# A change to a kernel

A Trainium2 kernel in raw Bass. Each change is traced through the code before it is run; then its result is given, and at the end why.

## The inputs

From the reference program:

~~~python
kernel_name = 'mk_recurrent_d2_jaxref_r8_bc4d9f'
~~~

The reference program's inputs, by name, type and shape:

~~~text
L0_attn_x: float32 [16, 256, 128]
L0_attn_gamma: float32 [128]
L0_attn_w_q: float32 [128, 1024]
L0_attn_w_kv: float32 [128, 2048]
L0_attn_null_kv: float32 [16, 4, 64]
L0_attn_q_scale: float32 [64]
L0_attn_k_scale: float32 [64]
L0_attn_w_out: float32 [1024, 128]
L0_ffn_gate_W: float32 [128, 8]
L0_ffn_gate_b: float32 [8]
L0_ffn_W1: float32 [8, 128, 512]
L0_ffn_b1: float32 [8, 512]
L0_ffn_W2: float32 [8, 512, 128]
L0_ffn_b2: float32 [8, 128]
L1_attn_Wq: float32 [128, 128]
L1_attn_Wk: float32 [128, 128]
L1_attn_Wv: float32 [128, 128]
L1_attn_Wfc: float32 [128, 128]
L1_attn_bfc: float32 [128]
L1_attn_gamma: float32 [128]
L1_attn_beta: float32 [128]
L1_ffn_Wg: float32 [128, 8]
L1_ffn_W1: float32 [8, 128, 512]
L1_ffn_b1: float32 [8, 512]
L1_ffn_W2: float32 [8, 512, 128]
L1_ffn_b2: float32 [8, 128]
~~~

## The kernel

This version passes the check below. Parts that the changes do not touch are left out, as marked.

~~~python
import concourse.bass as bass
from concourse import mybir
from contextlib import ExitStack
F32, I32 = mybir.dt.float32, mybir.dt.int32
ACT, ALU, AX = mybir.ActivationFunctionType, mybir.AluOpType, mybir.AxisListType
NB, N, D = 16, 256, 128
P = 128
T = NB * N
NT = T // P
H, DH = 16, 64
HC = H // 2
NNULL = 2
E, DFF = 8, 512
FC = DFF // P
# ... lines 15 to 23 left out
PERIOD = ((4, 11), (4, 27))
# ... lines 25 to 35 left out
EPS = 1e-5
# ... lines 37 to 40 left out
ROW = D + 1
# ... lines 42 to 45 left out
C_ID, C_TRI, C_NB, C_M1, C_W8, C_RS, C_THR, C_JJ = 0, 128, 256, 320, 576, 584, 840, 841
C_END = C_JJ + (NBLK1 + 1)
NPAIR = H // 2
NU, NQ = 12, 8
# ... lines 50 to 63 left out
    if isinstance(b, int) and b >= FB + 2:
        extra = {(1, 1): ("xt", "wt"), (3, 1): ("lg", "fold")}.get((g, part))
    return ring_uses(g, part, more) + ([(extra[b == FB + 2], max(b - FB - 3, 0), 0)] if extra else [])
# ... lines 67 to 73 stand in the diff
for _b in range(NB):
    for _u in step_order(_b):
        RING_AT[_b, _u] = RING_START + len(RING_AT)
RING_ALL = RING_START + len(RING_AT)
UNITS = [(0, 0), (0, 1), (0, 2), (0, 3), (1, 0), (1, 1), (1, 2), (1, 3), (0, 4), (0, 5), (1, 4), (1, 5)]
def block_kernel(nc, a):
# ... lines 80 to 85 left out
    with ctx:
# ... lines 87 to 90 left out
        bank = [ctx.enter_context(nc.psum_tensor(f"bank{i}", [P, 512], F32)) for i in range(8)]
        RING, SBANK, TBANK, MISC, OB = bank[0:2], bank[2:4], bank[4:6], bank[6], bank[7]
        const = sb("const", [P, C_END])
        ident, tri = const[:, C_ID:C_ID + P], const[:, C_TRI:C_TRI + P]
        nbias = const[:, C_NB:C_NB + 64]
        mask1 = const[:, C_M1:C_M1 + 256]
        ones = sb("ones", [P, P])
        fill = sb("fill", [P, FILL])
        pidx = sb("pidx", [P, 1])
        XN = sb("XN", [P, NT, ROW])
        RA = sb("RA", [P, NT * D])
        RS_ = sb("RS_", [P, NT, D])
        small = sb("small", [P, 640])
        qscale, gamma0, gamma1, beta1 = (small[:, i:i + 1] for i in range(4))
        kscale = small[:, 4:5]
        gateb = small[:, 8:16]
        wn = small[:, 16:48]
        bfc = small[:, 48:176]
        MV = small[:, 176:240].rearrange("p (n s) -> p n s", s=2)
        VE, RSTD, T1, T2 = (small[:, 240 + 32 * i:272 + 32 * i] for i in range(4))
        G1W, G2W = small[:, 368:400], small[:, 400:432]
        MSK = small[:, 336:432]
        ST6 = small[:, 432:624].rearrange("p (n s) -> p n s", s=6)
        gw1, gw0 = small[:, 624:632], small[:, 632:640]
# ... lines 115 to 123 left out
        raw = take(2 * 4 * 512).rearrange("p (t n) -> p t n", t=2)
        sq = take(2 * 512).rearrange("p (i n) -> p i n", i=2)
        spare = take(1600)
        qT = take(2 * HC * N).rearrange("p (i c n) -> p i c n", i=2, c=HC)
        kT = take(2 * HC * N).rearrange("p (i c n) -> p i c n", i=2, c=HC)
        alibi = take(H * N).rearrange("p (h n) -> p h n", h=H)
        wqkv = take(3 * H * DH)
# ... lines 131 to 136 left out
        nvw = take(D, 2 * H)
# ... lines 138 to 140 left out
        xa = take(2 * N).rearrange("p (i n) -> p i n", i=2)
        ss = take(64).rearrange("p (t n) -> p t n", t=2)
        rn = take(64).rearrange("p (t n) -> p t n", t=2)
        nw1, nw2, c15, mhalf = take(64), take(64), take(64), take(8)
        xh = take(64).rearrange("p (t n) -> p t n", t=2)
        nkT = take(2 * H)
# ... lines 147 to 158 left out
        XN2 = [buf.rearrange("p (t n) -> p t n", n=D)[:, i] for buf in
               (Vt[:, 1].rearrange("p t n -> p (t n)"), OT1[:, :, :].rearrange("p c n -> p (c n)")) for i in range(NT // 2)]
        pre = rB[:, :, :].rearrange("p c n -> p (c n)")[:, 0:10 * NT].rearrange("p (i j n) -> p i j n", i=5, j=2)
        nkp = rB[:, :, :].rearrange("p c n -> p (c n)")[0:2 * H, 512:640]
        VE2, RSTD2, T3, T4, NMR2 = (pre[:, i] for i in range(5))
# ... lines 164 to 187 left out
        FX, UX, CGX, HALF = take(E + 1), take(E + 1), take(E + 1), take(2 * E)
        FIRST, STEPS = take(2 * (E + 1)), take(2 * (E + 1))
        CMP, RSJ = take(NBLK1 * (E + 1)), take(NBLK1)
# ... lines 191 to 200 left out
        SROWS = take(NSMALL * ROW).rearrange("p (k d) -> p k d", k=NSMALL)
# ... lines 202 to 217 left out
        FFNB = (FFN0, FFN1)
# ... lines 219 to 225 left out
        rowtab = (rowtab0, rowtab1)
        TAB = (TAB0, [FX, UX, CGX, HALF, UNI, FIRST, STEPS, CMP, RSJ])
        OWN = (RA[:, SIZES[5] + SIZES[6] + 4 * D:SIZES[5] + SIZES[6] + 4 * D + NOWN[0] * ROW].rearrange("p (k d) -> p k d", d=ROW), YROWS1)
# ... lines 229 to 244 stand in the diff
                self.eng, self.s, self.n = eng, s, 0
            def __call__(self, ins):
                ins.then_inc(self.s, 1)
# ... lines 248 to 251 left out
        def ring_use(b, use):
            if isinstance(b, int):
                return RING_FIRST.index(use) if b == -1 else RING_AT[b, use]
            return b * RING_STEP + RING_START + step_order(b).index(use)
# ... lines 256 to 265 left out
        def rsqrt(eng, link, out, x, t1, t2, seed=True, rounds=3):
            if seed:
                link(eng.tensor_scalar(t1.bitcast(I32), x.bitcast(I32), 1, None, ALU.logical_shift_right))
                link(eng.tensor_scalar(out.bitcast(I32), t1.bitcast(I32), -1.0, RSQRT_MAGIC, ALU.mult, ALU.add))
                link(eng.tensor_scalar(t2, x, -0.5, None, ALU.mult))
            for _ in range(rounds):
                link(eng.tensor_tensor(t1, out, t2, ALU.mult))
                link(eng.tensor_tensor(t1, t1, out, ALU.mult))
                link(eng.scalar_tensor_tensor(out=out, in0=t1, scalar=1.5, in1=out, op0=ALU.add, op1=ALU.mult))
# ... lines 275 to 291 left out
        def norm_twice(v, link, src, i0, n, stats=True):
            if stats:
                for i in range(i0, i0 + n):
                    ins = v.bn_stats(ST6[:, i], src[:, i])
                link(ins)
            for i in range(i0, i0 + n):
                ins = v.bn_aggr(MV[:, i], ST6[:, i])
            link(ins)
            s = slice(i0, i0 + n)
            v.tensor_scalar(VE2[:, 0, s], MV[:, s, 1], EPS, None, ALU.add)
            link(v.tensor_scalar(VE2[:, 1, s], MV[:, s, 1], 1.0 + EPS, EPS * EPS, ALU.mult, ALU.add))
            rsqrt(v, link, RSTD2[:, :, s], VE2[:, :, s], T3[:, :, s], T4[:, :, s])
            v.scalar_tensor_tensor(out=NMR2[:, :, s], in0=MV[:, s, 0].unsqueeze(1).to_broadcast([P, 2, n]), scalar=-1.0,
                                   in1=RSTD2[:, :, s], op0=ALU.mult, op1=ALU.mult).then_inc(S["stats_ready"], 1)
        def first_norm(act, i0, n, stats):
            act.wait_ge(S["stats_ready"], stats)
            for i in range(i0, i0 + n):
                act.activation(XN[:, i, 0:D], RS_[:, i], ACT.Identity, bias=NMR2[:, 0, i:i + 1], scale=RSTD2[:, 0, i:i + 1])\
                   .then_inc(S["xn_ready"], 1)
# ... lines 311 to 315 left out
        def second_norm(v, i0, n, stats):
            v.wait_ge(S["stats_ready"], stats)
            for i in range(i0, i0 + n):
                v.tensor_scalar(XN2[i], RS_[:, i], MV[:, i, 0:1], RSTD2[:, 1, i:i + 1], ALU.subtract, ALU.mult)\
                 .then_inc(S["xn2_ready"], 1)
        def normalise_tiles(act, src, dst, i0, n, stats, done):
            act.wait_ge(S["stats_ready"], stats)
            for i in range(i0, i0 + n):
                act.activation(dst[:, i], src[:, i], ACT.Identity, bias=NMR[:, i:i + 1], scale=RSTD[:, i:i + 1])\
                   .then_inc(done, 1)
# ... lines 326 to 342 left out
            v.tensor_copy(et(TOT0), te(total[:, 0:256]).rearrange("p t e -> p e t")).then_inc(S["rank_evac"], 1)
# ... lines 344 to 350 left out
        def blocks(v, link, layer, held, nthr, parts=(0, 1)):
            FX, UX, CGX, HALF, UNI, _, _, CMP, _ = TAB[layer]
            cm = CMP[:, 0:E * nthr].rearrange("p (e k) -> p e k", e=E)
            half = HALF.rearrange("p (e k) -> p e k", k=2)
# ... lines 355 to 370 left out
        def owners(v, link, layer):
            FX, _, CGX, _, _, _, _, _, RSJ = TAB[layer]
# ... lines 373 to 379 left out
            v.tensor_scalar(owner[:, 0:n], RSJ[0:1, 0:n], -1.0, float(E - 1), ALU.add, ALU.min).then_inc(S["owner_ready"], 1)
            v.wait_ge(S["owner_ready"], layer + 1)
        def tables(v, link, layer, parts=(0, 1, 2)):
            FX, UX, CGX, _, _, FIRST, STEPS, _, RSJ = TAB[layer]
# ... lines 384 to 420 left out
                v.tensor_copy(slots[:, 0, :], KM0).then_inc(S["slots_ready"], 1)
# ... lines 422 to 466 left out
            v.tensor_copy(RUN, ahead[:, :, n]).then_inc(S["rank_evac"], 1)
# ... lines 468 to 472 left out
            v.tensor_scalar(slots[:, 1, t0:t0 + n], VAL[:, t0:t0 + n, 1], -1.0, None, ALU.mult).then_inc(S["slots_ready"], 1)
# ... lines 474 to 554 left out
        def ffn_sync(sp, layer, nblk, base, scattered, first_rows=None):
# ... lines 556 to 631 left out
        def ffn_tensor(pe, layer, nblk, base, counts, between=None):
            XT, HB, YB = bank[0:2], HBANKS[layer], bank[6:8]
            wb, _, xb, hT, xbT, _, _ = FFNB[layer]
# ... lines 635 to 716 left out
        def ffn_vector(v, layer, nblk, base, counts, flat=2 * NBUF, behind=None, between=None):
            XT, YB = bank[0:2], bank[6:8]
            _, b2b, xb, _, xbT, _, _ = FFNB[layer]
# ... lines 720 to 769 left out
            assert room[0] <= SIZES[1] + SIZES[2]
            return spare[:, room[0] - n:room[0]]
# ... lines 772 to 777 stand in the diff
        set_tiles = lambda m: slice(2 * SETS[m][0], 2 * SETS[m][-1] + 2)
        GROUPS = [(0, 1), (2, 3), (4, 5), (6, 7), (8, 9), (10,)]
# ... lines 780 to 784 left out
        def _(sp):
            def load_x(h):
                s = slice(*XPART[h:h + 2])
# ... lines 788 to 796 stand in the diff
                sp.dma_start(qscale[64 * h:64 * h + 64], a["L0_attn_q_scale"].unsqueeze(1)).then_inc(S["scales_in"], 16)
                sp.dma_start(kscale[64 * h:64 * h + 64], a["L0_attn_k_scale"].unsqueeze(1)).then_inc(S["scales_in"], 16)
            load_x(2)
            sp.dma_start(gateb, a["L0_ffn_gate_b"].unsqueeze(0).to_broadcast([P, E])).then_inc(S["gate_in"], 16)
            sp.dma_start(gw0, a["L0_ffn_gate_W"]).then_inc(S["gate_in"], 16)
            sp.dma_start(nvT, a["nvT"]).then_inc(S["w_in"], 16)
            sp.dma_start(wo0, a["L0_attn_w_out"].rearrange("(c p) n -> p c n", p=P)).then_inc(S["w_in"], 16)
            sp.dma_start(alibi, a["alibi"]).then_inc(S["alibi_in"], 16)
            sp.wait_ge(S["zero_done"], 2)
# ... lines 806 to 848 left out
                next_xa(FB, FB % 2)
                spread(FB)
# ... lines 851 to 862 stand in the diff
                if b - FB < len(SETS):
                    load_set(b - FB)
# ... lines 865 to 868 left out
            sp.wait_ge(S["comb_evac"], NB)
            sp.wait_ge(S["o_scaled"], (NB - 1) * 4)
            sp.dma_start(rdd, cT[2 * H:3 * H, :]).then_inc(S["recip_out"], 16)
            sp.wait_ge(S["recip_out"], NB * 16)
            for i in range(2):
                half = slice(i * NPAIR // 2, (i + 1) * NPAIR // 2)
# ... lines 875 to 892 left out
        def _(pool):
# ... lines 894 to 896 left out
            pool.memset(ones[:, :], 1.0).then_inc(S["ones_ready"], 1)
            pool.memset(mhalf, -0.5).then_inc(S["c15_ready"], 1)
            pool.memset(c15, 1.5).then_inc(S["c15_ready"], 1)
            pool.wait_ge(S["c15_ready"], 2)
            def squares(a_, use, slots=range(NQ)):
                for i in slots:
                    t, k = UNITS[i]
                    pool.wait_ge(S["ring_evac"], use(i) + 1)
                    if i >= 2:
# ... lines 906 to 916 stand in the diff
                        n += 1
                        pool.wait_ge(S["newton"], a_ * 12 + n)
                for t in range(2):
                    for k in range(4):
                        pool.tensor_tensor(raw[:, t, 512 * k:512 * k + 512].rearrange("p (h d) -> p h d", d=DH),
                                           raw[:, t, 512 * k:512 * k + 512].rearrange("p (h d) -> p h d", d=DH),
# ... lines 923 to 934 stand in the diff
                if not last:
                    pool.wait_ge(S["recip_in"], (b + 1) * 32)
                for i in range(4):
                    if last and i % 2 == 0:
                        pool.wait_ge(S[f"recip_half{i // 2}"], 32)
                    pool.wait_ge(S["o_evac"], b * 4 + (i + 1))
                    o = OT[p][:, 2 * i:2 * i + 2]
                    pool.tensor_tensor(o, o, rB[:, 2 * i:2 * i + 2], ALU.mult).then_inc(S["o_scaled"], 1)
# ... lines 943 to 960 left out
                pool.tensor_tensor(NMR[:, s], T1[:, s], RSTD[:, s], ALU.mult).then_inc(S["stats_ready"], 1)
# ... lines 962 to 999 left out
                    scatter_rows(pool, 0, 0, tiles[:n], "scattered")
# ... lines 1001 to 1034 left out
            norm_root(len(SETS) - 1)
# ... lines 1036 to 1039 left out
            last_rows()
            pool.wait_ge(S["filled"], 16 * (1 + NFILL))
            ffn_send(pool, 1, NBLK1, NBLK0)
# ... lines 1043 to 1049 stand in the diff
                    mm = pe.transpose(TBANK[g % 2][:, P * i:P * i + P], XN2[4 * g + i], ident)
                mm.then_inc(S["tok2_T"], 1)
            def logits(g):
                pe.wait_ge(S["gate_in"], 32)
                pe.wait_ge(S["tok2_evac"], g + 1)
                x = RA[:, 512 * g:512 * g + 512] if g else xa[:, :, :].rearrange("p i n -> p (i n)")
                for i in range(4):
                    mm = pe.matmul(OB[:, E * (4 * g + i):E * (4 * g + i + 1)], x[:, P * i:P * i + P], gw0, start=True, stop=True)
                mm.then_inc(S["logits_full"], 1)
# ... lines 1059 to 1062 left out
            def ranks1(g, out):
                t0, n = group_tiles(g)
                within, _, totals = rank_parts(g, out)
# ... lines 1066 to 1071 left out
                pe.matmul(totals[:, 1:n + 1], ones[:, :], M, start=True, stop=True).then_inc(S["rank_full"], 1)
            def turn1(m, out):
                t0, n = first_tile(m), 2 * len(SETS[m])
                pe.wait_ge(S["xn_ready"], NT + t0 + n)
                for i in range(n):
                    mm = pe.transpose(out[:, P * i:P * i + P], XN[:, t0 + i, 0:D], ident)
# ... lines 1078 to 1088 stand in the diff
                if not isinstance(n, int) or n >= 2:
                    pe.wait_ge(S["ring_evac"], n - 1)
                if use[0] == "unit":
                    t, k = UNITS[use[1]]
                    mm = pe.matmul(RING[bnk][:, :], xa[:, p, t * P:(t + 1) * P], wqkv[:, 512 * k:512 * k + 512],
                                   start=True, stop=True)
                elif use[0] == "wt":
                    pe.wait_ge(S["l1w_ready"], 1)
# ... lines 1097 to 1114 left out
            def scores(p, c):
                for t in range(2):
                    n = P * (t + 1)
                    for k in range(2):
                        r = 64 * k
                        mm = pe.matmul(SBANK[k][:, P * t:P * t + n], qT[r:r + 64, p, c, t * P:(t + 1) * P],
                                       kT[r:r + 64, p, c, 0:n], start=True, stop=True)
                mm.then_inc(S["s_full"], 1)
            def null_scores(p):
                for t in range(2):
                    mm = pe.matmul(MISC[:, 32 * t:32 * t + 32], xa[:, p, t * P:(t + 1) * P], wn, start=True, stop=True)
                mm.then_inc(S["sn_full"], 1)
# ... lines 1127 to 1152 left out
                pe.sem_inc(S["comb_seen"], 1)
# ... lines 1154 to 1182 left out
            def step(b, p, i, more=2, before=True, flushed=False):
# ... lines 1184 to 1189 left out
                for c in range(NPAIR):
# ... lines 1191 to 1221 left out
                    first = null_at(b) + 1 if before else NPAIR
                    if c >= first:
# ... lines 1224 to 1226 left out
                        if c == NPAIR - 1 and first > 4:
                            project(b - 1, 1 - p, 3)
                    ring(c, 1)
                    if g is not None and c == 2:
                        pe.wait_ge(S["comb_evac"], b)
                        pe.wait_ge(S["y_evac"], b - 1)
                        ranks1(g, MISC)
            def finish(b, p):
# ... lines 1235 to 1287 stand in the diff
            with pe.Fori(0, (FB - 1) // 2) as i:
                step(i * 2 + 2, 0, i + 1)
                step(i * 2 + 3, 1, i + 1)
            finish(FB, FB % 2)
            pe.wait_ge(S["comb_evac"], FB + 1)
            pe.wait_ge(S["o_evac"], 4 * (FB + 1))
            pe.wait_ge(S["ring_evac"], ring_use(FB, ("unit", NU - 1, 1)) + 1)
# ... lines 1295 to 1344 left out
            def turn_last(m):
                turn1(m, RT).then_inc(S["tok_T"], 1)
# ... lines 1347 to 1353 stand in the diff
            pe.wait_ge(S["o_evac"], 4 * NB)
            turn_last(8)
# ... lines 1356 to 1399 left out
            for n, q in enumerate(BYPE):
                pe.wait_ge(S["diag_ready"], n + 1)
                pe.wait_ge(S[f"y1_in{q}"], 32)
                for t in range(4):
                    for k in range(2):
                        mm = pe.matmul(MIXB[q][:, t * D:(t + 1) * D], DG[:, n, t, k], GA[:, k, 4 * q + t], start=(k == 0), stop=(k == 1))
# ... lines 1406 to 1411 stand in the diff
                w = wqkv[:, 512 * k:512 * k + 512]
# ... lines 1413 to 1421 stand in the diff
            def logits1(m, src):
                t0, n = first_tile(m), 2 * len(SETS[m])
                return act.activation(LG[:, E * t0:E * (t0 + n)], src[:, 0:E * n], ACT.Copy)
            def ring_out(use, n_use, bnk, p):
                act.wait_ge(S["ring_full"], n_use + 1)
                src = RING[bnk]
                kind, n = use[0], use[1]
                if kind == "unit":
                    t, k = UNITS[n]
                    dst = raw[:, t, 512 * k:512 * k + 512] if k < 4 else Vt[:, p, t, 512 * (k - 4):512 * (k - 3)]
# ... lines 1432 to 1448 left out
            def probs(b, p, c, k):
                act.wait_ge(S["ttr_done"], b * 16 + (2 * c + k + 1))
                h = 2 * c + k
                for t in range(2):
                    w = SPb[:, c % 2, 384 * k + P * t:384 * k + P * t + P * (t + 1)]
                    ins = act.activation(w, w, ACT.Exp, bias=nm[:, p, 16 * t + h:16 * t + h + 1], scale=-1.0,
# ... lines 1455 to 1459 left out
            def out_evac(b, p, i):
                act.wait_ge(S["o_full"], b * 4 + (i + 1))
# ... lines 1462 to 1468 stand in the diff
                        ring_out(use, ring_use(b, use), ring_bank(b, use), (p + use[2]) % 2)
                for c in range(NPAIR):
# ... lines 1471 to 1486 left out
                    if c == 4 and x1:
                        second_layer_norm(x1 - 1)
# ... lines 1489 to 1506 stand in the diff
            step(0, 0, before=False, first=(1, 2, 3, 4))
            step(1, 1, first=(0, 1, 2))
# ... lines 1509 to 1530 left out
            def turned1(b):
# ... lines 1532 to 1550 left out
            def last_copy():
                t0, n = group_tiles(5)
                for i in range(n):
                    act.activation(XNC[:, i, 0:D], xr[:, t0 + i], ACT.Identity, bias=NMR[:, t0 + i:t0 + i + 1],
                                   scale=RSTD[:, t0 + i:t0 + i + 1]).then_inc(S["copied"], 1)
# ... lines 1556 to 1600 left out
        @block.vector
        def _(v):
# ... lines 1603 to 1609 stand in the diff
                x, y, half = (m[:, :, :].rearrange("p t n -> p (t n)") for m in (ss, rn, xh))
                v.wait_ge(S["ss_done"], (a_ + 1) * NQ)
                v.tensor_scalar(x, x, 1e-24, None, ALU.max).then_inc(S["seed_step"], 1)
                v.wait_ge(S["seed_step"], a_ * 2 + 1)
                v.tensor_scalar(half, x, -0.5, None, ALU.mult)
                v.tensor_scalar(y.bitcast(I32), x.bitcast(I32), 1, None, ALU.logical_shift_right)\
                 .then_inc(S["seed_step"], 1)
                v.wait_ge(S["seed_step"], a_ * 2 + 2)
                v.tensor_scalar(y.bitcast(I32), y.bitcast(I32), -1.0, RSQRT_MAGIC,
                                ALU.mult, ALU.add).then_inc(S["seed_done"], 1)
            R = 2 * H
# ... lines 1621 to 1631 stand in the diff
                link(v.tensor_tensor(nk2, nkp, nkp, ALU.mult))
                link(v.tensor_reduce(VE[0:R, 0:1], nk2, AX.X, ALU.add))
# ... lines 1634 to 1665 stand in the diff
                link(v.tensor_tensor(T2, RSTD2[:, 0], VE2[:, 1], ALU.mult))
                link(v.tensor_tensor(T2, T2, RSTD2[:, 1], ALU.mult))
                v.tensor_tensor(te(LOG0), te(OB[:, 0:256]), T2.unsqueeze(2).to_broadcast([P, NT, E]), ALU.mult)\
                 .then_inc(S["lg_read"], 1)
                v.wait_ge(S["lg_read"], 1)
                link(v.tensor_tensor(te(LOG0), te(LOG0), gateb.unsqueeze(1).to_broadcast([P, NT, E]), ALU.add))
            def null_scores(b, p):
                v.wait_ge(S["sn_full"], b + 1)
                v.wait_ge(S["newton"], b * 12 + 12)
                for t in range(2):
                    ins = v.tensor_tensor(snr[:, 32 * t:32 * t + 32].rearrange("p (h n) -> p h n", n=2),
                                          MISC[:, 32 * t:32 * t + 32].rearrange("p (h n) -> p h n", n=2),
                                          rn[:, t, 0:H].unsqueeze(2).to_broadcast([P, H, 2]), ALU.mult)
                ins.then_inc(S["sn_step"], 1)
                v.wait_ge(S["sn_step"], b * 3 + 1)
                v.scalar_tensor_tensor(out=nsn[:, p], in0=snr, scalar=-1.0, in1=nbias, op0=ALU.mult,
                                       op1=ALU.subtract).then_inc(S["sn_step"], 1)
                v.wait_ge(S["sn_step"], b * 3 + 2)
                v.tensor_reduce(nmn[:, p], nsn[:, p].rearrange("p (h n) -> p h n", n=2), AX.X, ALU.min).then_inc(S["sn_step"], 1)
                v.wait_ge(S["sn_step"], b * 3 + 3)
# ... lines 1686 to 1700 left out
                    v.tensor_copy(PTb[:, c % 2, 384 * k:384 * k + 384], TBANK[k][:, 0:384]).then_inc(S["pt_evac"], 1)
# ... lines 1702 to 1705 left out
            def denominators(b, p):
# ... lines 1707 to 1712 left out
                v.reciprocal(comb[:, :, 2 * H:3 * H], dsum.rearrange("p (t h) -> p t h", t=2)).then_inc(S["rd1_done"], 1)
                v.wait_ge(S["rd1_done"], b + 1)
                for t in range(2):
                    ins = v.tensor_tensor(comb[:, t, 0:2 * H].rearrange("p (h n) -> p h n", n=2),
                                          pn[:, 32 * t:32 * t + 32].rearrange("p (h n) -> p h n", n=2),
                                          comb[:, t, 2 * H:3 * H].unsqueeze(2).to_broadcast([P, H, 2]), ALU.mult)
                ins.then_inc(S["comb_ready"], 1)
            def comb_out(b):
# ... lines 1721 to 1727 stand in the diff
                v.tensor_scalar(wturn[:, 3], wv1, T2[:, 0:1], None, ALU.subtract).then_inc(S["l1w_ready"], 1)
            def yT_out(b, p):
                v.wait_ge(S["y_full"], b + 1)
                v.tensor_scalar(OT[p][:, 0, :], MISC[:, 0:N], 0.5, None, ALU.mult).then_inc(S["yT_evac"], 1)
            def y_back(b):
                v.wait_ge(S["y_turned"], b + 1)
                v.tensor_copy(RS_[:, bass.ds(b * 2, 2), :].rearrange("p t d -> p (t d)"), MISC[:, N:2 * N]).then_inc(S["y_evac"], 1)
# ... lines 1735 to 1737 left out
            def norm_rows(m):
                i0, n = first_tile(m), 2 * len(SETS[m])
# ... lines 1740 to 1746 left out
            def step(b, p, more=2, routing=False, before=True, flushed=False, x1=None):
                for c in range(NPAIR):
# ... lines 1749 to 1800 left out
                    if x1 and b + 1 in RANK_STEP and c > 3:
                        if c == 4:
                            v.wait_ge(S["ring_evac"], ring_use(b, ("lg", b - FB - 3, 0)) + 1)
                        mask_part(v, link, RANK_STEP[b + 1], c - 4)
                    if c == NPAIR - 1:
                        denominators(b, p)
# ... lines 1807 to 1827 stand in the diff
            for b in range(FB + 1):
                step(b, b % 2, routing=b == 0, before=b > 0)
# ... lines 1830 to 1963 left out
                v.tensor_tensor(OF[:, 1, sl], OF[:, 1, sl], GA[:, 0, sl], ALU.mult).then_inc(S["mixed_in"], 1)
# ... lines 1965 to 2010 left out
    nkp = np.zeros((2 * H, P), np.float32)
    nvT = np.zeros((P, HC, 2 * H), np.float32)
    for h in range(H):
        half = slice(DH * (h % 2), DH * (h % 2) + DH)
# ... lines 2015 to 2018 left out
        w2 = np.asarray(inputs[f'L{l}_ffn_W2']).reshape(E, FC, P, D).transpose(0, 2, 1, 3).reshape(E, P, DFF)
# ... lines 2020 to 2032 left out
~~~

## The check

Each version is built for the chip and then run in the instruction-level simulator with its race detector on. The run must end, and the outputs must be finite and agree with the reference within bounds. A version can fail by a data race, a semaphore race, a deadlock, NaN or inf, wrong values, a read of memory that it has not written, or a refusal by the build. The simulator fills memory that was never written with NaN and refuses most reads of bytes that still belong to an earlier tile. The race detector takes semaphore waits and drains, with what follows from them, as order. Queue order serves between TensorE's matmuls and transposes, except in the row-tile case below; on another engine it does not order a compute instruction's write after an earlier compute instruction's read, whatever the distance. It also counts as data races, when nothing orders them, two engines on one PSUM bank and 32-partition quadrant, reads included; two matmuls from different row tiles of one tiling mode into one bank and quadrant; and two Pool instructions in which different Q7 cores both read or both write the same 16 partitions, the cores being counted from each operand's start partition. A wait on an engine's compute instruction covers its earlier compute instructions. Most reads of SBUF or PSUM bytes last written under another tensor's name are refused, padding included.

## Change 1, to the kernel above

~~~diff
--- before.py
+++ after.py
@@ -67,7 +67,8 @@
 def step_order(b):
     return [u for g in range(NPAIR) for part in (0, 1) for u in step_uses(b, g, part)]
 RING_FIRST = [("unit", u, 0) for u in range(NU)] + [("qk", 0, 0)] + \
-             [use for i in range(1, 8) for use in (("qk", i, 0), ("unit", i - 1, 1))] + [("unit", 7, 1)]
+             [use for i in range(1, 5) for use in (("qk", i, 0), ("unit", i - 1, 1))] + \
+             [("qk", i, 0) for i in range(5, 8)] + [("unit", i, 1) for i in range(4, 8)]
 RING_START = len(RING_FIRST)
 RING_STEP = len(step_order(0))
 RING_AT = {}
@@ -229,16 +230,16 @@
         th = RA[:, SIZES[5] + SIZES[6]:SIZES[5] + SIZES[6] + 4 * D].rearrange("p (i n) -> p i n", i=2)
         LG0 = OT1[:, :, :].rearrange("p c n -> p (c n)")
         S = {n: sem(n) for n in (
-            "const_in", "x_in0", "x_in1", "x_in2", "gate_in", "gate1_in", "gamma_in", "wq_in", "wkv_in", "wq_scaled", "wkv_scaled", "nkp_in", "alibi_in", "lg_read", "nv_full", "nv_evac", "scales_in", "w_in", "zero_done", "xe_zero", "ones_ready", "c15_ready", "dve_step",
+            "const_in", "ident_in", "wk_in", "wv_in", "wv_scaled", "xn2_late", "x_in0", "x_in1", "x_in2", "gate_in", "gamma_in", "wq_in", "wq_scaled", "wk_scaled", "nkp_in", "alibi_in", "lg_read", "null_full", "null_evac", "sq_act", "late_seeds", "late_roots", "scales_in", "w_in", "zero_done", "xe_zero", "ones_ready", "c15_ready", "dve_step",
             "stats_ready", "xn_ready", "xn2_ready", "tok_T", "tok_evac", "tok2_T", "tok2_evac", "logits_full", "lg_evac", "mask_ready",
-            "rank_full", "rank_evac", "scale_ready", "nk_ready", "nk_full", "nk_evac", "wqT_full", "wqT_evac", "wn_full", "wn_evac", "owner_ready", "slots_ready", "scattered",
-            "xa_in0", "xa_in1", "ring_full", "ring_evac", "sq_done", "ss_done", "seed_done", "newton", "qn_done", "seed_step", "pn_scaled",
+            "rank_full", "rank_evac", "scale_ready", "nk_ready", "wqT_evac", "owner_ready", "slots_ready", "scattered",
+            "xa_in0", "xa_in1", "ring_full", "ring_evac", "sq_done", "ss_done", "seed_done", "newton", "qn_done", "seed_step",
             "sn_full", "s_full", "scores_seen", "ttr_done", "sn_step", "exp_done", "nsub_done", "pn_done", "den_step", "pt_full",
-            "pt_evac", "comb_ready", "comb_seen", "sp_seen", "comb_full", "comb_evac", "recip_out", "recip_in", "o_full", "o_evac", "o_scaled",
+            "pt_evac", "comb_ready", "comb_seen", "comb_full", "comb_evac", "recip_out", "recip_in", "o_full", "o_evac", "o_scaled",
             "y_full", "y_evac", "yT_evac", "y_turned",
             *[f"rows_in{q}" for q in range(NBUF)], *[f"w_in{q}" for q in range(NBUF)], "xT_full", "xT_evac", "h_full", "gelu_done",
             "ye_full", "ye_evac", "send_seen", *[f"sent{q}" for q in range(NPLACES)], "ids_ready", "filled", "x1_in0", "x1_in1", "tanh_done", "y_ready", "gated", "rows_known", "root_step",
-            *[f"y1_in{q}" for q in range(8)], "second_scaled", "first", "tables_ready", "turned1", "mixed", "silu_done", "mixed_in", "l1w_in", "l1w_ready", "z1_full", "z1_evac", "v1_full", "v1_evac", "s1_full", "ttr1_done", "exp1_done", "pt1_full",
+            *[f"y1_in{q}" for q in range(8)], "second_scaled", "first", "tables_ready", "mixed", "silu_done", "mixed_in", "l1w_ready", "z1_full", "z1_evac", "v1_full", "v1_evac", "s1_full", "ttr1_done", "exp1_done", "pt1_full",
             "pt1_evac", "o1_full", "rd1_done", "rd_layer1", "o1_done", "attn1_done", "copied", "pads_ready", "first3", "copy_ids", "recip_half0", "recip_half1", "gate_exp", "single_rows", "norm_kept", "diag_ready", "mixed_sums", "out_ready", "out_done", "wexp")}
         class Chain:
             def __init__(self, eng, s):
@@ -772,6 +773,9 @@
         M1_0, RANK0, INC0, ROWS0, CNT0, PZ0, KM0 = (behind_tables(n) for n in (256, 256, 256, 256, 64, NT, NT))
         LOG0, EQ0, TOT0, MX0 = LG0[:, 0:256], LG0[:, 256:512], LG0[:, 512:768], LG0[:, 768:768 + NT]
         xr = RA[:, :].rearrange("p (t d) -> p t d", d=D)
+        FIRST_SQ = [qkT[:, 1].rearrange("p c n -> p (c n)")[:, 512 * i:512 * i + 512] for qkT in (qT, kT) for i in range(4)]
+        XN2_DVE, XN2_ACT = (0, 4, 5), (1, 2, 3, 6, 7)
+        SQ_POOL, SQ_ACT = (0, 2, 4), (1, 3, 5, 6, 7)
         XPART = (0, 4, 16, NT)
         SETS = [(0, 1), (2, 3), (4, 5), (6, 7)] + [(b,) for b in range(8, NB - 2)] + [(NB - 2, NB - 1)]
         first_tile = lambda m: 2 * SETS[m][0]
@@ -788,9 +792,11 @@
                 sp.dma_start(RS_[:, s], x_v[:, s]).then_inc(S[f"x_in{h}"], 16)
             load_x(0)
             sp.dma_start(gamma0, a["L0_attn_gamma"].unsqueeze(1)).then_inc(S["gamma_in"], 16)
-            sp.dma_start(const[:, :], a["const"]).then_inc(S["const_in"], 16)
+            sp.dma_start(ident, a["const"][:, C_ID:C_ID + P]).then_inc(S["ident_in"], 16)
             sp.dma_start(wqkv[:, 0:H * DH], a["L0_attn_w_q"]).then_inc(S["wq_in"], 16)
-            sp.dma_start(wqkv[:, H * DH:3 * H * DH], a["L0_attn_w_kv"]).then_inc(S["wkv_in"], 16)
+            sp.dma_start(wqkv[:, H * DH:2 * H * DH], a["L0_attn_w_kv"][:, 0:H * DH]).then_inc(S["wk_in"], 16)
+            sp.dma_start(wqkv[:, 2 * H * DH:3 * H * DH], a["L0_attn_w_kv"][:, H * DH:2 * H * DH]).then_inc(S["wv_in"], 16)
+            sp.dma_start(const[:, C_ID + P:C_END], a["const"][:, C_ID + P:C_END]).then_inc(S["const_in"], 16)
             sp.dma_start(nkp, a["nkp"]).then_inc(S["nkp_in"], 16)
             load_x(1)
             for h in range(2):
@@ -851,12 +857,12 @@
             ffn_sync(sp, 0, NBLK0, 0, 16 * NT, attention_between)
             all_sent(sp, 0)
             load_set(0)
-            sp.dma_start(gamma1, a["L1_attn_gamma"].unsqueeze(1)).then_inc(S["l1w_in"], 16)
-            sp.dma_start(beta1, a["L1_attn_beta"].unsqueeze(1)).then_inc(S["l1w_in"], 16)
-            sp.dma_start(bfc, a["L1_attn_bfc"].unsqueeze(0).to_broadcast([P, D])).then_inc(S["l1w_in"], 16)
+            sp.dma_start(gamma1, a["L1_attn_gamma"].unsqueeze(1)).then_inc(S["w_in"], 16)
+            sp.dma_start(beta1, a["L1_attn_beta"].unsqueeze(1)).then_inc(S["w_in"], 16)
+            sp.dma_start(bfc, a["L1_attn_bfc"].unsqueeze(0).to_broadcast([P, D])).then_inc(S["w_in"], 16)
             for w, name in ((wq1, "L1_attn_Wq"), (wk1, "L1_attn_Wk"), (wv1, "L1_attn_Wv"), (wfc, "L1_attn_Wfc")):
-                sp.dma_start(w, a[name]).then_inc(S["l1w_in"], 16)
-            sp.dma_start(gw1, a["L1_ffn_Wg"]).then_inc(S["gate1_in"], 16)
+                sp.dma_start(w, a[name]).then_inc(S["w_in"], 16)
+            sp.dma_start(gw1, a["L1_ffn_Wg"]).then_inc(S["gate_in"], 16)
             for b in range(FB + 1, NB):
                 if b > FB + 1:
                     spread(b - 1)
@@ -906,11 +912,13 @@
                         pool.wait_ge(S["ss_done"], a_ * NQ + (i - 1))
                     r = raw[:, t, 512 * k:512 * k + 512]
                     pool.tensor_tensor(sq[:, i % 2], r, r, ALU.mult).then_inc(S["sq_done"], 1)
-            def normalise(a_):
+            def normalise(a_, newton=True):
                 pool.wait_ge(S["seed_done"], a_ + 1)
                 y, n = rn[:, :, :].rearrange("p t n -> p (t n)"), 0
                 x = xh[:, :, :].rearrange("p t n -> p (t n)")
-                for _ in range(3):
+                if not newton:
+                    pool.wait_ge(S["newton"], (a_ + 1) * 12)
+                for _ in range(3 if newton else 0):
                     for out, i0, i1, op in ((nw1, y, y, ALU.mult), (nw2, nw1, x, ALU.mult),
                                             (nw1, nw2, c15, ALU.add), (y, y, nw1, ALU.mult)):
                         pool.tensor_tensor(out, i0, i1, op).then_inc(S["newton"], 1)
@@ -923,12 +931,29 @@
                                            rn[:, t, 8 * k:8 * k + 8].unsqueeze(2).to_broadcast([P, 8, DH]),
                                            ALU.mult).then_inc(S["qn_done"], 1)
             pool.wait_ge(S["gamma_in"], 16)
-            pool.wait_ge(S["wkv_in"], 16)
-            for k in range(2, 6):
+            pool.wait_ge(S["wk_in"], 16)
+            for k in range(2, 4):
                 w = wqkv[:, 512 * k:512 * k + 512]
-                pool.tensor_tensor(w, w, gamma0.to_broadcast([P, 512]), ALU.mult).then_inc(S["wkv_scaled"], 1)
-            squares(0, lambda i: ring_use(-1, ("unit", i, 0)))
-            normalise(0)
+                pool.tensor_tensor(w, w, gamma0.to_broadcast([P, 512]), ALU.mult).then_inc(S["wk_scaled"], 1)
+            for i in SQ_POOL:
+                t, k = UNITS[i]
+                pool.wait_ge(S["ring_evac"], ring_use(-1, ("unit", i, 0)) + 1)
+                r = raw[:, t, 512 * k:512 * k + 512]
+                pool.tensor_tensor(FIRST_SQ[i], r, r, ALU.mult).then_inc(S["sq_done"], 1)
+            pool.wait_ge(S["late_seeds"], 1)
+            y, x = RSTD2[:, :, 4:16], T4[:, :, 4:16]
+            w1, w2, w3 = (m[:, 0:24].rearrange("p (k i) -> p k i", k=2) for m in (nw1, nw2, c15))
+            for n in range(3):
+                pool.tensor_tensor(w1, y, y, ALU.mult).then_inc(S["late_roots"], 1)
+                pool.wait_ge(S["late_roots"], 4 * n + 1)
+                pool.tensor_tensor(w2, w1, x, ALU.mult).then_inc(S["late_roots"], 1)
+                pool.wait_ge(S["late_roots"], 4 * n + 2)
+                pool.tensor_tensor(w1, w2, w3, ALU.add).then_inc(S["late_roots"], 1)
+                pool.wait_ge(S["late_roots"], 4 * n + 3)
+                pool.tensor_tensor(y, y, w1, ALU.mult).then_inc(S["late_roots"], 1)
+                if n < 2:
+                    pool.wait_ge(S["late_roots"], 4 * n + 4)
+            normalise(0, newton=False)
             squares(1, lambda i: ring_use(-1, ("unit", i, 1)))
             def scale_out(b, p):
                 last = isinstance(b, int) and b == NB - 1
@@ -1043,7 +1068,10 @@
         @block.tensor
         def _(pe):
             def tokens(g):
-                pe.wait_ge(S["xn2_ready"], 4 * g + 4)
+                if g in XN2_DVE:
+                    pe.wait_ge(S["xn2_ready"], 4 * XN2_DVE.index(g) + 4)
+                else:
+                    pe.wait_ge(S["xn2_late"], 4 * XN2_ACT.index(g) + 4)
                 if g >= 2:
                     pe.wait_ge(S["tok2_evac"], g - 1)
                 for i in range(4):
@@ -1078,11 +1106,11 @@
                 return mm
             def logits1(m, out):
                 t0, n = first_tile(m), 2 * len(SETS[m])
-                pe.wait_ge(S["gate1_in"], 16)
+                pe.wait_ge(S["gate_in"], 16 * 3)
                 for i in range(n):
                     mm = pe.matmul(out[:, E * i:E * i + E], RSf[:, P * (t0 + i):P * (t0 + i + 1)], gw1, start=True, stop=True)
                 return mm
-            pe.wait_ge(S["const_in"], 16)
+            pe.wait_ge(S["ident_in"], 16)
             tokens(0)
             def ring_in(use, bnk, b, p):
                 n = ring_use(b, use)
@@ -1235,53 +1263,64 @@
                 weigh(b, p, NPAIR - 1)
                 turn_comb(b)
             def nulls():
+                pe.wait_ge(S["const_in"], 16)
                 pe.wait_ge(S["w_in"], 16 * 2)
                 pe.wait_ge(S["ones_ready"], 1)
                 pe.matmul(MISC[:, 2 * P:2 * P + 1], tri, ones[:, 0:1], start=True, stop=True)
                 for c in range(HC):
                     mm = pe.matmul(MISC[0:2 * H, P:2 * P], nvT[:, c], wo0[:, c], start=(c == 0), stop=(c == HC - 1))
-                mm.then_inc(S["nv_full"], 1)
+                mm.then_inc(S["null_full"], 1)
                 for c in range(HC):
                     mm = pe.transpose(SBANK[c // 4][:, P * (c % 4):P * (c % 4) + P], wqkv[:, P * c:P * c + P], ident)
-                mm.then_inc(S["wqT_full"], 1)
+                mm.then_inc(S["null_full"], 1)
             def null_keys():
                 pe.wait_ge(S["nk_ready"], 1)
-                pe.wait_ge(S["nv_evac"], 1)
-                pe.transpose(MISC[:, 0:2 * H], nkp, ident[0:2 * H, 0:2 * H]).then_inc(S["nk_full"], 1)
+                pe.wait_ge(S["null_evac"], 1)
+                pe.transpose(MISC[:, 0:2 * H], nkp, ident[0:2 * H, 0:2 * H]).then_inc(S["null_full"], 1)
             def null_weights():
-                pe.wait_ge(S["nk_evac"], 1)
+                pe.wait_ge(S["null_evac"], 2)
                 pe.wait_ge(S["wqT_evac"], 1)
                 for c in range(HC):
                     mm = pe.matmul(MISC[:, 4 * c:4 * c + 4], wqT[:, c], nkT[:, 4 * c:4 * c + 4], start=True, stop=True)
-                mm.then_inc(S["wn_full"], 1)
+                mm.then_inc(S["null_full"], 1)
             pe.wait_ge(S["tok2_evac"], 1)
             for use in RING_FIRST:
                 if use[0] == "unit" and use[2] == 0 and use[1] < 4 or use[1:] in ((8, 0), (9, 0)):
                     k = UNITS[use[1]][1]
-                    pe.wait_ge(S["wq_scaled" if k < 2 else "wkv_scaled"], k % 2 + 1 if k < 2 else k - 1)
+                    pe.wait_ge(S[("wq_scaled", "wk_scaled", "wv_scaled")[k // 2]], k % 2 + 1)
                 if use == ("qk", 0, 0):
                     nulls()
                 ring_in(use, ring_bank(-1, use), -1, use[2])
                 if use[0] == "unit" and use[2] == 1:
                     u = use[1]
-                    if u == NQ - 1:
-                        pe.wait_ge(S["ring_evac"], ring_use(-1, ("qk", NQ - 1, 0)) + 1)
-                        scores(0, 0)
                     if u == 0:
                         logits(0)
-                    if u >= 2:
-                        tokens(u - 1)
-                    if u >= 3:
-                        logits(u - 2)
+                    if u == 1:
+                        tokens(1)
+                    if u == 2:
+                        logits(1)
+                        tokens(2)
+                    if u == 3:
+                        logits(2)
+                        tokens(3)
                     if u == 4:
+                        logits(3)
+                        tokens(4)
+                    if u == 5:
                         null_keys()
-                    if u == 5:
+                        tokens(5)
+                        logits(4)
+                    if u == 6:
                         null_weights()
-                    if u == 6:
-                        pe.wait_ge(S["wn_evac"], 1)
+                        tokens(6)
+                        logits(5)
+                    if u == 7:
+                        pe.wait_ge(S["null_evac"], 3)
                         null_scores(0)
             tokens(7)
             logits(6)
+            pe.wait_ge(S["ring_evac"], ring_use(-1, ("qk", NQ - 1, 0)) + 1)
+            scores(0, 0)
             logits(7)
             step(0, 0, 0, before=False)
             step(1, 1, 0)
@@ -1347,7 +1386,7 @@
             def logits_last(m):
                 pe.wait_ge(S["tok_evac"], m - len(SETS) + 4)
                 logits1(m, RT).then_inc(S["logits_full"], 1)
-            pe.wait_ge(S["l1w_in"], 16 * 7)
+            pe.wait_ge(S["w_in"], 16 * (2 + 7))
             pe.wait_ge(S["ring_evac"], RING_ALL)
             pe.wait_ge(S["pt_evac"], 16 * NB)
             pe.wait_ge(S["comb_evac"], NB)
@@ -1406,6 +1445,8 @@
                 mm.then_inc(S["mixed"], 1)
         @block.scalar
         def _(act):
+            act.wait_ge(S["ones_ready"], 1)
+            act.activation(small[:, 5:6], ones[:, 0:1], ACT.Copy)
             act.wait_ge(S["gamma_in"], 16)
             act.wait_ge(S["wq_in"], 16)
             for k in range(2):
@@ -1413,9 +1454,12 @@
                 act.activation(w, w, ACT.Copy, scale=gamma0).then_inc(S["wq_scaled"], 1)
             def tokens_out(g):
                 act.wait_ge(S["tok2_T"], g + 1)
-                dst = RA[:, 512 * g:512 * g + 512] if g else xa[:, :, :].rearrange("p i n -> p (i n)")
-                act.activation(dst, TBANK[g % 2][:, :], ACT.Copy).then_inc(S["tok2_evac"], 1)
-            tokens_out(0)
+                act.activation(RA[:, 512 * g:512 * g + 512], TBANK[g % 2][:, :], ACT.Copy).then_inc(S["tok2_evac"], 1)
+            def second_norm_late(g):
+                act.wait_ge(S["stats_ready"], 2 if g < 4 else 3)
+                for i in range(4 * g, 4 * g + 4):
+                    act.activation(XN2[i], RS_[:, i], ACT.Identity, bias=NMR2[:, 1, i:i + 1], scale=RSTD2[:, 1, i:i + 1])\
+                       .then_inc(S["xn2_late"], 1)
             def tokens1(m, src):
                 t0, n = first_tile(m), 2 * len(SETS[m])
                 return act.activation(RSf[:, P * t0:P * (t0 + n)], src[:, 0:P * n], ACT.Copy)
@@ -1462,7 +1506,7 @@
                 act.activation(OT[p][:, 2 * i:2 * i + 2], OB[:, :].rearrange("p (c n) -> p c n", c=2), ACT.Copy)\
                    .then_inc(S["o_evac"], 1)
             def second_layer_norm(m):
-                normalise_tiles(act, xr, XN[:, :, 0:D], first_tile(m), 2 * len(SETS[m]), 3 + m, S["xn_ready"])
+                normalise_tiles(act, xr, XN[:, :, 0:D], first_tile(m), 2 * len(SETS[m]), 4 + m, S["xn_ready"])
             def step(b, p, more=2, before=True, x1=None, first=()):
                 def ring(c, part):
                     for use in step_uses(b, c, part):
@@ -1489,18 +1533,28 @@
                     if c in first:
                         first_norm_kept(act, 4 * (c + 5 * b), 4)
             for use in RING_FIRST:
-                if use == ("unit", 4, 0):
-                    first_norm(act, 0, 4, 1)
                 if use == ("qk", 0, 0):
-                    act.wait_ge(S["wqT_full"], 1)
+                    act.wait_ge(S["null_full"], 2)
                     for o in range(2):
                         ins = act.activation(wqT[:, 4 * o:4 * o + 4], SBANK[o][:, :].rearrange("p (c n) -> p c n", c=4),
                                              ACT.Copy)
                     ins.then_inc(S["wqT_evac"], 1)
                     act.wait_ge(S["scale_ready"], 1)
                 ring_out(use, ring_use(-1, use), ring_bank(-1, use), use[2])
-                if use[0] == "unit" and use[2] == 1 and use[1] >= 2:
-                    tokens_out(use[1] - 1)
+                if use == ("unit", NU - 1, 0):
+                    first_norm(act, 0, 4, 1)
+                if use[0] == "unit" and use[2] == 0 and use[1] in SQ_ACT:
+                    t, k = UNITS[use[1]]
+                    act.wait_ge(S["ring_evac"], ring_use(-1, use) + 1)
+                    act.activation(FIRST_SQ[use[1]], raw[:, t, 512 * k:512 * k + 512], ACT.Square).then_inc(S["sq_act"], 1)
+                if use == ("qk", 0, 0):
+                    second_norm_late(1)
+                if use in (("unit", 0, 1), ("unit", 1, 1)):
+                    second_norm_late(use[1] + 2)
+                if use in (("unit", 4, 1), ("unit", 5, 1)):
+                    second_norm_late(use[1] + 2)
+                if use[0] == "unit" and use[2] == 1 and 1 <= use[1] <= 6:
+                    tokens_out(use[1])
             tokens_out(7)
             for k in range(2):
                 probs(0, 0, 0, k)
@@ -1603,7 +1657,7 @@
             link = Chain(v, S["dve_step"])
             def sums(a_, i):
                 t, k = UNITS[i]
-                v.wait_ge(S["sq_done"], a_ * NQ + (i + 1))
+                v.wait_ge(S["sq_done"], a_ * NQ + (i + 1 - len(SQ_ACT)))
                 v.tensor_reduce(ss[:, t, 8 * k:8 * k + 8], sq[:, i % 2].rearrange("p (h d) -> p h d", d=DH),
                                 AX.X, ALU.add).then_inc(S["ss_done"], 1)
             def seeds(a_):
@@ -1621,11 +1675,31 @@
             v.wait_ge(S["x_in0"], 16)
             norm_twice(v, link, RS_, 0, 4)
             second_norm(v, 0, 4, 1)
-            v.wait_ge(S["scales_in"], 64)
-            link(v.tensor_scalar(T1[:, 0:1], qscale, kscale, 8.0, ALU.mult, ALU.mult))
-            v.tensor_copy(qscale, T1[:, 0:1]).then_inc(S["scale_ready"], 1)
-            v.wait_ge(S["scale_ready"], 1)
-            v.wait_ge(S["x_in1"], 16)
+            v.wait_ge(S["tok2_T"], 1)
+            v.tensor_copy(xa[:, :, :].rearrange("p i n -> p (i n)"), TBANK[0][:, :]).then_inc(S["tok2_evac"], 1)
+            v.wait_ge(S["gamma_in"], 16)
+            v.wait_ge(S["wv_in"], 16)
+            for k in range(4, 6):
+                w = wqkv[:, 512 * k:512 * k + 512]
+                v.tensor_scalar(w, w, gamma0, None, ALU.mult).then_inc(S["wv_scaled"], 1)
+            def late_variances(i0, n):
+                for i in range(i0, i0 + n):
+                    ins = v.bn_aggr(MV[:, i], ST6[:, i])
+                link(ins)
+                s = slice(i0, i0 + n)
+                v.tensor_scalar(VE2[:, 0, s], MV[:, s, 1], EPS, None, ALU.add)
+                link(v.tensor_scalar(VE2[:, 1, s], MV[:, s, 1], 1.0 + EPS, EPS * EPS, ALU.mult, ALU.add))
+                rsqrt(v, link, RSTD2[:, :, s], VE2[:, :, s], T3[:, :, s], T4[:, :, s], rounds=0)
+                v.sem_inc(S["late_seeds"], 1)
+            def late_shift(i0, n):
+                s = slice(i0, i0 + n)
+                v.scalar_tensor_tensor(out=NMR2[:, :, s], in0=MV[:, s, 0].unsqueeze(1).to_broadcast([P, 2, n]), scalar=-1.0,
+                                       in1=RSTD2[:, :, s], op0=ALU.mult, op1=ALU.mult).then_inc(S["stats_ready"], 1)
+            def scales():
+                v.wait_ge(S["scales_in"], 64)
+                link(v.tensor_scalar(T1[:, 0:1], qscale, kscale, 8.0, ALU.mult, ALU.mult))
+                v.tensor_copy(qscale, T1[:, 0:1]).then_inc(S["scale_ready"], 1)
+                v.wait_ge(S["scale_ready"], 1)
             def null_norm():
                 v.wait_ge(S["nkp_in"], 16)
                 nk2 = PTb[0:R, 0, 0:P]
@@ -1634,32 +1708,53 @@
                 link(v.tensor_scalar(VE[0:R, 0:1], VE[0:R, 0:1], 1e-24, None, ALU.max))
                 rsqrt(v, link, RSTD[0:R, 0:1], VE[0:R, 0:1], T1[0:R, 0:1], T2[0:R, 0:1])
                 v.tensor_scalar(nkp, nkp, RSTD[0:R, 0:1], None, ALU.mult).then_inc(S["nk_ready"], 1)
+            v.wait_ge(S["x_in1"], 16)
             for i in range(4, 16):
-                v.bn_stats(ST6[:, i], RS_[:, i])
+                ins = v.bn_stats(ST6[:, i], RS_[:, i])
+            link(ins)
+            late_variances(4, 12)
+            for i in range(NQ):
+                t, k = UNITS[i]
+                if i in SQ_POOL:
+                    v.wait_ge(S["sq_done"], SQ_POOL.index(i) + 1)
+                else:
+                    v.wait_ge(S["sq_act"], SQ_ACT.index(i) + 1)
+                v.tensor_reduce(ss[:, t, 8 * k:8 * k + 8], FIRST_SQ[i].rearrange("p (h d) -> p h d", d=DH),
+                                AX.X, ALU.add).then_inc(S["ss_done"], 1)
+            seeds(0)
+            v.wait_ge(S["seed_done"], 1)
+            y, half, t1 = (m[:, :, :].rearrange("p t n -> p (t n)") for m in (rn, xh, ss))
+            for i in range(3):
+                link(v.tensor_tensor(t1, y, half, ALU.mult))
+                link(v.tensor_tensor(t1, t1, y, ALU.mult))
+                ins = v.scalar_tensor_tensor(out=y, in0=t1, scalar=1.5, in1=y, op0=ALU.add, op1=ALU.mult)
+                if i < 2:
+                    link(ins)
+            ins.then_inc(S["newton"], 12)
+            v.wait_ge(S["late_roots"], 12)
+            late_shift(4, 12)
+            scales()
+            v.wait_ge(S["x_in2"], 16)
+            for j in range(16, NT):
+                ins = v.bn_stats(ST6[:, j], RS_[:, j])
+            link(ins)
+            norm_twice(v, link, RS_, 16, NT - 16, False)
+            second_norm(v, 16, 4, 3)
+            second_norm(v, 20, 4, 3)
             null_norm()
-            for i in range(NQ):
-                sums(0, i)
-                if i >= 2:
-                    if i == 2:
-                        v.wait_ge(S["x_in2"], 16)
-                    for j in range(3 * i + 10, min(3 * i + 13, NT)):
-                        ins = v.bn_stats(ST6[:, j], RS_[:, j])
-            seeds(0)
-            link(ins)
-            norm_twice(v, link, RS_, 4, NT - 4, False)
-            second_norm(v, 4, 4, 2)
             for kept, x in ((G1W, RSTD2), (G2W, NMR2)):
                 v.tensor_copy(kept, x[:, 0]).then_inc(S["norm_kept"], 1)
-            v.wait_ge(S["nv_full"], 1)
+            v.wait_ge(S["null_full"], 1)
             link(v.tensor_copy(pidx[:, :], MISC[:, 2 * P:2 * P + 1]))
             def token_ids():
                 return v.tensor_scalar(XN[:, :, D].bitcast(I32), const[:, C_JJ:C_JJ + NT], float(P), pidx[:, :], ALU.mult, ALU.add)
             token_ids()
-            v.tensor_copy(nvw, MISC[0:R, P:2 * P]).then_inc(S["nv_evac"], 1)
-            second_norm(v, 8, 8, 2)
+            v.tensor_copy(nvw, MISC[0:R, P:2 * P]).then_inc(S["null_evac"], 1)
+            sums(1, 0)
+            sums(1, 1)
             def null_evac():
-                v.wait_ge(S["nk_full"], 1)
-                v.tensor_scalar(nkT, MISC[:, 0:R], qscale, None, ALU.mult).then_inc(S["nk_evac"], 1)
+                v.wait_ge(S["null_full"], 3)
+                v.tensor_scalar(nkT, MISC[:, 0:R], qscale, None, ALU.mult).then_inc(S["null_evac"], 1)
             def first_logits():
                 v.wait_ge(S["logits_full"], NT // 4)
                 v.wait_ge(S["gate_in"], 32)
@@ -1721,7 +1816,7 @@
                 v.wait_ge(S["comb_full"], b + 1)
                 v.tensor_copy(cT, MISC[0:3 * H, 0:N]).then_inc(S["comb_evac"], 1)
             def fold_weights():
-                v.wait_ge(S["l1w_in"], 16 * 7)
+                v.wait_ge(S["w_in"], 16 * (2 + 7))
                 link(v.tensor_reduce(T2[:, 0:1], wv1, AX.X, ALU.add))
                 link(v.tensor_scalar(T2[:, 0:1], T2[:, 0:1], 1.0 / D, None, ALU.mult))
                 v.tensor_copy(wturn[:, 4], beta1.to_broadcast([P, D]))
@@ -1807,21 +1902,15 @@
                         if before:
                             yT_out(b - 1, 1 - p)
             SUMS = {2: (0,), 3: (1,), 4: (2, 3), 5: (4, 5), 6: (6, 7)}
-            sums(1, 0)
-            second_norm(v, 16, 4, 2)
-            sums(1, 1)
+            sums(1, 2)
+            sums(1, 3)
             null_evac()
-            second_norm(v, 20, 4, 2)
-            sums(1, 2)
-            second_norm(v, 24, 4, 2)
-            sums(1, 3)
-            v.wait_ge(S["wn_full"], 1)
-            v.tensor_copy(wn, MISC[:, 0:R]).then_inc(S["wn_evac"], 1)
-            second_norm(v, 28, 4, 2)
-            for i in range(4, NQ):
-                if i == 6:
-                    null_scores(0, 0)
+            sums(1, 4)
+            v.wait_ge(S["null_full"], 4)
+            v.tensor_copy(wn, MISC[:, 0:R]).then_inc(S["null_evac"], 1)
+            for i in range(5, NQ):
                 sums(1, i)
+            null_scores(0, 0)
             seeds(1)
             v.wait_ge(S["alibi_in"], 16)
             rows_max(0, 0, 0)
~~~

### Trace

**Step 1. Inventory, in diff order.**
- `RING_FIRST`: qk 5 to 7 now precede units 4 to 7 of batch 1.
- Semaphores: renames, merges (`null_full`, `null_evac`, `gate_in`, `w_in`), 11 new names, 14 removed.
- New `FIRST_SQ` slots in `qT[:, 1]`, `kT[:, 1]`; engine lists.
- SP: const and kv loads split in two; layer-1 loads count on `w_in` and `gate_in`.
- Pool: scales k weights only, squares units 0, 2, 4, runs Newton for tiles 4 to 15, and skips Newton in `normalise(0)`.
- PE: token, logit and null order; new wait counts.
- ACT: `small[:, 5:6]` write, squares, `second_norm_late`, `tokens_out` 1 to 7.
- DVE: copies group 0 to `xa`, scales v weights, late variances, eight reduces, Newton for `rn`, then scales, last norms, null work, sums.
- `second_layer_norm` waits for `4 + m`.

**Step 2. Ring order.** Old length is 12+1+14+1 = 28; the new one is 12+1+8+3+4 = 28. `RING_START` and its parity hold. Unit i of batch 1 overwrites the `raw` block of `UNITS[i]`. In the old list it follows qk i+1, or qk 7 for unit 7. In the new list units 0 to 3 still follow qk 1 to 4, and units 4 to 7 follow qk 7. No block is overwritten earlier relative to its qk.

**Step 3. First squares.** Each of `qT[:, 1]` and `kT[:, 1]` has 8*256 = 2048 floats, four slots of 512, so eight slots. Could an evacuation hit them first? The first list holds only `("qk", i, 0)`, half 0. Half 1 comes after `normalise(1)`, which needs `seed_done` 2, issued after all eight reduces. ACT waits on `ring_evac` before squaring `raw` that it just wrote. DVE waits `sq_done` 1, 2, 3 for units 0, 2, 4 and `sq_act` 1 to 5 for 1, 3, 5, 6, 7. Pool overwrites `raw` only after `seed_done`, which follows those waits.

**Step 4. `sq_done` counts.** Pool gives 3, then eight per later batch. `sums(1, i)` waits 8+i+1-5 = i+4; the matching increment is 3+i+1 = i+4. For a_=2, i=7: 19 against 3+8+8 = 19. Equal. `squares(1)` at i=2 waits `ss_done` 9, from `sums(1, 0)`; the last slot waits 14.

**Step 5. Newton for `rn`.** `seeds(0)` leaves seed in `rn`, -0.5x in `xh`; its `seed_done` wait covers them. DVE loops `t1=y*half`, `t1=t1*y`, `y=(t1+1.5)*y`, linked. The last adds 12 to `newton`, so Pool's wait of (0+1)*12 is met; a_=1 continues from 13, and `null_scores(0, 0)` waits 12. Is an increment of 12 legal on a compute instruction? The Trainium skill's front page says compute semaphores increment by 1, which reads as the contrast with DMA's 16. Whether the builder refuses 12 is not decided by a printed line. It stays as a residual risk.
Does `sums(1, 0)` overwrite `ss` while the last op reads it? Between them `scales()` waits on later DVE instructions, which covers the read.

**Step 6. Tiles 4 to 15.** `rounds=0` gives the seed in `RSTD2` and -0.5x in `T4`; `link` waits before `v.sem_inc(S["late_seeds"], 1)`. Pool views are [P,2,12] of `nw1`, `nw2`, `c15`: 24 of 64 columns, and `c15_ready` 2 was waited on. Waits 1, 2, 3, 4, ... 11 chain the operations. The last, number 12, has no Pool wait: can `normalise(1)` rewrite `nw1` under its read? `squares(1)` at i=2 waits `ss_done` 9, and DVE reached that after `late_roots` 12. Ordered. `late_shift` waits 12 too, then gives `stats_ready` 2. ACT reading `RSTD2` after `stats_ready` 2 is thus behind Pool. DVE later writes columns 16 to 31 only.

**Step 7. `stats_ready`.** It now gets 1, 2, 3 from DVE before Pool's layer-norm increments; `4 + m` replaces `3 + m`. Groups 1 to 3 wait 2, groups 6 and 7 wait 3. Any wait in omitted lines cannot be checked.

**Step 8. Token groups.** `xn2_ready`: groups 0, 4, 5 give 4, 8, 12. `xn2_late`: groups 1, 2, 3, 6, 7 give 4, 8, 12, 16, 20, ACT's issue order. PE `tokens(2)` waits `tok2_evac` 1, DVE's copy of `TBANK[0]`; `tokens(3)` waits 2, `tokens(7)` waits 6. ACT's first `tok2_evac` increment needs `tok2_T` 2, hence DVE's copy first, so no mixing. `TBANK[1]` is finally drained before `logits(7)` passes `tok2_evac` 8.

**Step 9. Deadlock walk.** Units 0 to 11 need q scaling (ACT), k scaling (Pool), v scaling (DVE, before any square). `unit 8` waits `wv_scaled` 1, `unit 9` waits 2. ACT at qk 0 waits `null_full` 2 (PE `nulls`, DMA and `ones_ready` only) and `scale_ready`, which needs `late_roots` 12; Pool depends only on units and `late_seeds`. PE's qk 0 comes after `normalise(0)` work, fed by DVE before `late_roots`. Middle: PE after unit 2 runs `logits(1)`, needing `tok2_evac` 2; ACT does `tokens_out(1)` after unit 1, and PE issued `tokens(1)` there. Unit 4: `tokens(4)` needs `xn2_ready` 8, given before `sums(1, 0)`. Unit 5: `null_keys` needs `nk_ready` and `null_evac` 1, both before `sums(1, 0)`. Unit 6: `null_weights` needs `null_evac` 2, after `sums(1, 3)`, available from unit 3's square. Unit 7: `null_evac` 3 follows `sums(1, 4)` and `null_full` 4. Last: `logits(7)` needs ACT's `tokens_out(7)`, waiting on `tokens(7)` already issued. No cycle.

**Step 10. MISC, SBANK.** DVE reads of `MISC` sit between `null_full` 1, 3, 4 and `null_evac` 1, 2, 3, which PE awaits before each rewrite. `scores(0, 0)` writes `SBANK` after `wqT_evac`, waited on in `null_weights`, and after the evacuation of qk 7.

**Step 11. XN2 aliasing.** Tiles 0 to 15 lie in `Vt[:, 1]`, first overwritten by batch-1 units 8 to 11, after PE's transposes. `LOG0` in `OT1` is written after `logits_full` 8. `pre` in `rB` ends at column 320; `nkp` starts at 512.

**Step 12. Merged DMA semaphores.** `gate_in` 32 is waited on by `logits` and `first_logits`; the third DMA is issued after `all_sent(sp, 0)`, downstream of routing. `w_in` 32 guards `nulls`; layer 1 waits 144 = 9*16, all DMAs. Partial totals decide nothing.

**Step 13. Split const and other names.** `ident_in` guards transposes; `nulls` waits `const_in` before `tri`. `token_ids` reads `C_JJ` after `null_full` 1, hence after that. `small[:, 5:6]` lies between `kscale` (4) and `gateb` (8). ACT waits `ones_ready` first. Removed `pn_scaled`, `sp_seen` and `turned1` have no printed use; omitted lines cannot be read. The semaphore total falls by 3.

**Step 14. Weighing.** No ordering or count failure follows. The riskiest new access is Pool's in-place Newton on `RSTD2[:, :, 4:16]`, closed by `v.wait_ge(S["late_roots"], 12)` before `late_shift`. Residual doubts are the increment of 12 and omitted waits. The forecast is a pass.

Verdict before the run: it passes the check (chance of passing: 83 in 100).

### Result

The version passed the check. It also gave the right result on a Trainium2 chip.

## Why change 1 passed

A near version failed with a semaphore race:

~~~text
SemaphoreRace: Pool (I-2146) increments semaphore 151:sq_done from 3 to 8 and is not ordered after DVE (I-11885)'s wait for it >= 1, which can be met by Pool (I-2141) (incremented it to 1) and also by this update: on hardware the wait may pass after either.
~~~

From that version to this one:

~~~diff
--- before.py
+++ after.py
@@ -941,5 +941,4 @@
                 r = raw[:, t, 512 * k:512 * k + 512]
                 pool.tensor_tensor(FIRST_SQ[i], r, r, ALU.mult).then_inc(S["sq_done"], 1)
-            pool.sem_inc(S["sq_done"], NQ - len(SQ_POOL))
             pool.wait_ge(S["late_seeds"], 1)
             y, x = RSTD2[:, :, 4:16], T4[:, :, 4:16]
@@ -1659,5 +1658,5 @@
             def sums(a_, i):
                 t, k = UNITS[i]
-                v.wait_ge(S["sq_done"], a_ * NQ + (i + 1))
+                v.wait_ge(S["sq_done"], a_ * NQ + (i + 1 - len(SQ_ACT)))
                 v.tensor_reduce(ss[:, t, 8 * k:8 * k + 8], sq[:, i % 2].rearrange("p (h d) -> p h d", d=DH),
                                 AX.X, ALU.add).then_inc(S["ss_done"], 1)
~~~

The place where it could most easily have broken is DVE's first reads of the squares. DVE waits for `sq_done` 1, 2, 3, and each value must mean that one Pool `tensor_tensor` into `FIRST_SQ` has finished.

In this version only `.then_inc(S["sq_done"], 1)` on those instructions reaches these values. The next Pool squares come behind `normalise(0, newton=False)`, whose `seed_done` wait lies behind all eight DVE waits.

The near version kept the old numbering with `pool.sem_inc(S["sq_done"], NQ - len(SQ_POOL))`, which adds 8 - 3 = 5. That is the message's "from 3 to 8". Nothing ordered it after DVE's wait for 1. The Trainium skill's PSUM page says a sequencer instruction's increment may fire while earlier engine work is in flight, so DVE could have read unfinished squares; that version's chip run is not shown.

This version drops the addition and lowers the wait to `a_ * NQ + (i + 1 - len(SQ_ACT))`. Batch 1 then waits for i + 4, exactly what 3 + (i + 1) increments give.

The rule behind the message: an increment that can also meet a wait, but that the wait did not count, must be ordered after the wait or after the increments that the wait counted. The new `v.sem_inc(S["late_seeds"], 1)` follows a linked `rsqrt` whose result is already waited for.

The trace in hindsight. The forecast was right. Step 4 decided it, recounting `sq_done` as 3 plus eight per later batch: i + 4 for batch 1, and 19 for a_=2, i=7. Step 3 supplied the order, since Pool's later squares lie behind `seed_done`. The trace did not say why a bulk adjustment of the count would be unsafe, but it did note the linked wait ahead of `late_seeds`.

The result settles step 5's doubt about `ins.then_inc(S["newton"], 12)`: the build, the simulator and the chip run accepted it. Steps 7, 13 and 14 left waits or uses in omitted lines open; the pass found no fault in them on this build.

To carry over. When work moves off an engine and its semaphore gets fewer increments, check that the waits were renumbered, and that any standalone increment added to restore the old total is ordered, for every earlier wait it could meet, after that wait or after the increments that the wait counted.
